# Edge-featured graph attention layers with softmax per destination node

A Trainium2 kernel in raw Bass, and a series of changes to it. Each change is traced through the code, then its result is given.

Edges lie as `T` columns on 128 partitions and are handled in groups of `GT`, blocks of `SB` and super-blocks of `SUP` columns, layer by layer. For each column gpsimd gathers source-node rows from `nf_tab` into one of `RING` `rows` buffers, scalar puts the edge features into the same buffer, and tensor transposes each group and multiplies it by the layer's weights. Scalar and vector turn the results into scores and weighted running sums `U`, which sync stores to `u_tab` and gpsimd gathers back per node into `z`. Vector and tensor then make the next node features `nf`, which gpsimd scatters into `edge_first` for the following layer. Each engine runs its own program, and counting semaphores alone order the engines and the DMAs, with 16 counts for every DMA.

## The inputs

The reference program's inputs, by name, type and shape:

~~~text
x: float32 [3125, 32]
src: int32 [103125]
dst: int32 [103125]
edge_attr_32: float32 [103125, 32]
L0_gnn_W_ni: float32 [3, 32, 128]
L0_gnn_W_nj: float32 [3, 32, 128]
L0_gnn_W_fij: float32 [3, 32, 128]
L0_gnn_W_node: float32 [3, 32, 128]
L0_gnn_attn: float32 [3, 4, 32]
L0_gnn_bias: float32 [3, 128]
~~~

## The kernel

This version passes the check below. Parts that the changes do not touch are left out, as marked.

~~~python
from contextlib import ExitStack
import concourse.bass as bass
from concourse import mybir
F32 = mybir.dt.float32
I32 = mybir.dt.int32
ALU = mybir.AluOpType
ACT = mybir.ActivationFunctionType
AX = mybir.AxisListType
P = 128
GT = 4
SB = 16
SUBS = 3
SUP = SB * SUBS
RING = 3
LEAD = 8
BIG = 1e38
FAR = float(1 << 20)
SLOPE = 0.2
def egat_kernel(nc, x, src, dst, edge_attr, W_ni, W_nj, W_fij, W_node, attn, bias, out):
    N, D = x.shape
    E = src.shape[0]
    L, H, _ = attn.shape
    HD = H * D
    C = D + 1
    K = C + 2 * D
    DST0, EF0 = C, C + D
    NG = -(-E // (P * GT))
    T = NG * GT
    NS = -(-T // SUP)
    NB = -(-T // SB)
    GB = SB // GT
    GS = SUP // GT
    FULL = E // T
    REST = E - FULL * T
    NQ = 125
    NCOL = N // NQ
    M = H + D
    W1 = SB + 1
    CH = C * H
    UR = CH + H
    HALF = [(0, D // 2), (D // 2, C)]
    assert NQ * NCOL == N and HD == P and FULL < P and E < P * T and NB == NS * SUBS
    def sup_w(s):
        return min(SUP, T - s * SUP)
    def sub_w(b):
        return min(SB, T - b * SB)
    def groups_to(q):
        l, s = divmod(q, NS)
        return l * NG + min((s + 1) * GS, NG)
    def scores_to(k):
        l, b = divmod(k, NB)
        return l * NG + min((b + 1) * GB, NG)
    nf_tab = nc.dram_tensor("nf_tab", (N, D), F32, kind="Internal").ap()
    ef_tab = nc.dram_tensor("ef_tab", (P * T, D), F32, kind="Internal").ap()
    edge_first = nc.dram_tensor("edge_first", (P * T, D), F32, kind="Internal").ap()
    u_tab = nc.dram_tensor("u_tab", (P * T, UR), F32, kind="Internal").ap()
    dst_tab = nc.dram_tensor("dst_tab", (P, T), F32, kind="Internal").ap()
    run_tab = nc.dram_tensor("run_tab", (N + 1, 1), F32, kind="Internal").ap()
    FULL16 = FULL // 16 * 16
    whole = [slice(a, b) for a, b in ((0, FULL16), (FULL16, FULL)) if b > a]
    NW = len(whole)
# ... lines 62 to 64 left out
    attr_blk = edge_attr[0:FULL * T, :].rearrange("(p t) d -> p t d", t=T)
    with ExitStack() as ctx:
        def sb(name, shape, dt=F32):
            return ctx.enter_context(nc.sbuf_tensor(name, shape, dt))
        def ps(name, shape):
            return ctx.enter_context(nc.psum_tensor(name, shape, F32))
        def sem(name):
            return ctx.enter_context(nc.semaphore(name))
        rows = [sb(f"rows{s}", [P, SUP * K]) for s in range(RING)]
        rows3 = [r[:, :].rearrange("p (t k) -> p t k", k=K) for r in rows]
        first_st = [sb(f"first_st{s}", [P, SUP * D]) for s in range(2)]
        first3 = [a[:, :].rearrange("p (t d) -> p t d", d=D) for a in first_st]
        ef_st = [sb(f"ef_st{s}", [P, SUP * D]) for s in range(2)]
        ef_st3 = [a[:, :].rearrange("p (t d) -> p t d", d=D) for a in ef_st]
        ef_new = sb("ef_new", [P, 2 * SUP * D])
        U = [sb(f"U{s}", [P, CH * W1]) for s in range(2)]
        mx = [sb(f"mx{s}", [P, H * W1]) for s in range(2)]
        mx3 = [a[:, :].rearrange("p (t h) -> p t h", h=H) for a in mx]
        up = [sb(f"up{s}", [P, SB * UR]) for s in range(2)]
        up3 = [a[:, :].rearrange("p (t c) -> p t c", c=UR) for a in up]
        sc = [sb(f"sc{s}", [P, H * SB]) for s in range(2)]
        sc3 = [a[:, :].rearrange("p (t h) -> p t h", h=H) for a in sc]
        e_dec = [sb(f"e_dec{s}", [P, H * W1]) for s in range(2)]
        ed3 = [a[:, :].rearrange("p (t h) -> p t h", h=H) for a in e_dec]
        e_wt = [sb(f"e_wt{s}", [P, H * SB]) for s in range(2)]
        xT = [sb(f"xT{s}", [P, GT * P]) for s in range(2)]
        f_low2 = sb("f_low", [P, 2 * GT * P])
        f_low = [f_low2[:, y * GT * P:(y + 1) * GT * P] for y in range(2)]
        lr2 = sb("lr", [P, 2 * GT * P])
        lr = [lr2[:, y * GT * P:(y + 1) * GT * P] for y in range(2)]
        src_sb = sb("src_sb", [P, T], I32)
        same = sb("same", [P, T])
        cut = sb("cut", [P, T])
        ident = sb("ident", [P, P])
        nf = sb("nf", [P, NCOL * D])
        nf3 = nf[0:NQ, :].rearrange("q (b d) -> q b d", d=D)
        x_sb = sb("x_sb", [NQ, NCOL * D])
        w_edge = [sb(f"w_edge{l}", [K, HD]) for l in range(L)]
        w_out = [sb(f"w_out{l}", [P, M]) for l in range(L)]
        w_node = [sb(f"w_node{l}", [P, D]) for l in range(L)]
        w_mean = sb("w_mean", [P, L * D])
        first_idx = sb("first_idx", [P, NCOL], I32)
        last_idx = sb("last_idx", [P, NCOL], I32)
        has_edge = sb("has_edge", [P, NCOL])
        d1_idx = sb("d1_idx", [P, 1], I32)
        joined = sb("joined", [P, P])
        apart = sb("apart", [P, P])
        end_get = sb("end_get", [P, 1], I32)
        end_put = sb("end_put", [P, 1], I32)
        nf_d1 = sb("nf_d1", [P, D])
        m_spread = sb("m_spread", [P, H * P])
        jw = sb("jw", [P, H * P])
        jwT = sb("jwT", [P, H * P])
        m_in = sb("m_in", [P, H])
        m_all = sb("m_all", [P, H])
        j_exp = sb("j_exp", [P, 2, H])
        j_wts = sb("j_wts", [P, 2, H])
        u_end = sb("u_end", [P, UR])
        u_in = sb("u_in", [P, CH])
        rden = sb("rden", [P, NCOL * H])
        z = sb("z", [P, NCOL * UR])
        z3 = z[0:NQ, :].rearrange("q (b c) -> q b c", c=UR)
        s_nd = sb("s_nd", [P, NCOL * HD])
        s4 = s_nd[0:NQ, :].rearrange("q (b d h) -> q b d h", h=H, d=D)
        xT_ps2 = ps("xT_ps", [P, 2 * GT * P])
        xT_ps = [xT_ps2[:, y * GT * P:(y + 1) * GT * P] for y in range(2)]
        f_ps = [ps(f"f_ps{s}", [P, GT * P]) for s in range(2)]
        o_ps = ps("o_ps", [P, GT * P])
        wide_ps = ps("wide_ps", [P, 2 * GT * P])
        dbc = [wide_ps[:, y * GT * P:(y + 1) * GT * P] for y in range(2)]
        wts = dbc[0][:, (C - D // 2) * W1:(C - D // 2) * W1 + H * SB]
        n_ps = wide_ps[0:NQ, 0:NCOL * D]
        runs_ps = ps("runs_ps", [P, GT * P])
        same_b = [runs_ps[:, s * SUP:(s + 1) * SUP] for s in range(2)]
        cut_b = [runs_ps[:, (2 + s) * SUP:(3 + s) * SUP] for s in range(2)]
        dcol = up[0][:, 0:T + 1].bitcast(I32)
        dcolf = up[1][:, 0:T + 1]
        xmp = jw[:, 0:P].bitcast(I32)
        first_f, next_f, node_f, part_f = (rden[:, a * NCOL:(a + 1) * NCOL] for a in range(4))
        mean = m_spread[0:NQ, 0:NCOL]
        var = m_spread[0:NQ, NCOL:2 * NCOL]
        xc = U[0][0:NQ, 0:NCOL * D].rearrange("q (b d) -> q b d", d=D)
        xsq = U[1][0:NQ, 0:NCOL * D].rearrange("q (b d) -> q b d", d=D)
        x3 = x_sb[:, :].rearrange("q (b d) -> q b d", d=D)
        below = z[:, 0:NCOL * P].rearrange("q (b p) -> q b p", p=P)
        pt = m_spread[:, 2 * NCOL:2 * NCOL + 8]
        slots = [a[:, c * T:(c + 1) * T] for a, n in
                 ((rows[1], SUP * K // T), (rows[2], SUP * K // T), (ef_new, 2 * SUP * D // T),
                  (U[0], CH * W1 // T), (U[1], CH * W1 // T), (z, NCOL * UR // T),
                  (s_nd, NCOL * HD // T), (f_low2, 1), (lr2, 1)) for c in range(n)]
        assert len(slots) >= NCOL
        zeroed = sem("zeroed")
        made = sem("made")
        dst_in = sem("dst_in")
        src_in = sem("src_in")
        x_in = sem("x_in")
        w_in = sem("w_in")
        w_made = sem("w_made")
        prep = sem("prep")
        lasts_t = sem("lasts_t")
        rooted = sem("rooted")
        dst_out = sem("dst_out")
        chunk_idx = sem("chunk_idx")
        chunk_in = [sem(f"chunk_in{w}") for w in range(5)]
        counted = sem("counted")
        run_out = sem("run_out")
        run_in = sem("run_in")
        run_end_in = sem("run_end_in")
        normed = sem("normed")
        nf_ready = sem("nf_ready")
        tab_out = sem("tab_out")
        first_clear = sem("first_clear")
        first_out = sem("first_out")
        d1_in = sem("d1_in")
        src_rows = [[sem(f"src_rows{s}_{a}") for a in range(GS)] for s in range(RING)]
        ef_in = [sem(f"ef_in{s}") for s in range(2)]
        ef_clear = sem("ef_clear")
        ef_put = sem("ef_put")
        first_in = [sem(f"first_in{s}") for s in range(2)]
        sliced = sem("sliced")
        dst_spread = sem("dst_spread")
        turned = sem("turned")
        xT_ready = sem("xT_ready")
        f_ready = sem("f_ready")
        f_low_ready = sem("f_low_ready")
        lr_ready = sem("lr_ready")
        o_ready = sem("o_ready")
        sc_ready = sem("sc_ready")
        ef_ready = sem("ef_ready")
        ef_out = [sem(f"ef_out{s}") for s in range(2)]
        max_begun = sem("max_begun")
        max_done = sem("max_done")
        expo_done = sem("expo_done")
        wt_ready = sem("wt_ready")
        dbc_ready = sem("dbc_ready")
# ... lines 200 to 212 left out
        u_fixed = sem("u_fixed")
        z_in = [sem(f"z_in{a}") for a in range(3)]
        nd = sem("nd")
        s_turned = sem("s_turned")
        sT_ready = sem("sT_ready")
        n_ready = sem("n_ready")
        x_out = sem("x_out")
        groups = [range(g, min(g + GT, NCOL)) for g in range(0, NCOL, GT)]
        parts = [range(0, 2), range(2, 4), range(4, len(groups))]
        part_cols = [range(groups[p[0]][0], groups[p[-1]][-1] + 1) for p in parts]
        col_part = [a for a, cols in enumerate(part_cols) for _ in cols]
        NPART = len(parts)
        assert part_cols[2][0] * D == GT * P
        JS, NDS = 11, 3 * NPART
        WAVES = 5
        WCOLS = NCOL // WAVES
        DB = NQ
        DSTEP = -(-D // (GS - 3))
        WI = 16 * (5 + H)
        ENDJ = NG + 8
        REST_SUPS = -(-REST // SUP)
        def ef_loads(q):
            if q >= NS:
                return 1
            return NW + 1 if q < REST_SUPS else NW
        def ef_in_count(q):
            return 16 * sum(ef_loads(a) for a in range(q % 2, q + 1, 2))
        def visits(q, a):
            return sum((v % NS) * GS + a < NG for v in range(q % RING, q + 1, RING))
        def carry_of(u, w):
            return u[:, 0:CH * (w + 1)].rearrange("p (c t h) -> p c t h", t=w + 1, h=H)
        def ef_stores_to(q):
            return 16 * (q // 2 + 1)
        with nc.Block() as block:
            @block.sync
            def _(eng):
                def store_nf():
                    eng.dma_start(nf_tab.rearrange("(q b) c -> q (b c)", b=NCOL), nf[0:NQ, :]
                                  ).then_inc(tab_out, 16)
                def load_first(q):
                    s = q % NS
                    if q >= 2:
                        eng.wait_ge(dst_spread, (q - 1) * D)
                    eng.wait_ge(first_out, (q // NS + 1) * 16 * NCOL)
                    eng.dma_start(first_st[q % 2][:, 0:sup_w(s) * D],
                                  first_blk[:, s * SUP * D:(s * SUP + sup_w(s)) * D]
                                  ).then_inc(first_in[q % 2], 16)
                def load_ef(q):
                    l, s = divmod(q, NS)
                    w, to = sup_w(s), ef_st3[q % 2]
                    if q >= 2:
# ... lines 264 to 275 left out
                    else:
                        eng.wait_ge(ef_out[(q - NS) % 2], ef_stores_to(q - NS))
                        eng.dma_start(ef_st[q % 2][:, 0:w * D],
                                      ef_blk[:, s * SUP * D:(s * SUP + w) * D]
                                      ).then_inc(ef_in[q % 2], 16)
                def store_ef(q):
                    s = q % NS
                    w = sup_w(s)
                    eng.wait_ge(ef_ready, groups_to(q))
                    eng.dma_start(ef_blk[:, s * SUP * D:(s * SUP + w) * D],
                                  ef_new[:, (q % 2) * SUP * D:(q % 2 * SUP + w) * D]
                                  ).then_inc(ef_out[q % 2], 16)
                def store_u(k):
                    b = k % NB
                    eng.wait_ge(up_ready, 2 * k + 2)
                    w = sub_w(b)
                    eng.dma_start(u_blk[:, b * SB * UR:(b * SB + w) * UR], up[k % 2][:, 0:w * UR]
                                  ).then_inc(u_out[k % 2], 16)
# ... lines 294 to 305 left out
                for a in whole:
                    eng.dma_start(src_sb[a, :], src2[a, :]).then_inc(src_in, 16)
                eng.dma_start(src_sb[FULL:FULL + 1, 0:REST],
                              src[FULL * T:E].rearrange("(p t) -> p t", p=1)).then_inc(src_in, 16)
                eng.wait_ge(prep, 1)
# ... lines 311 to 337 left out
                for l in range(L):
                    q0, k0 = l * NS, l * NB
                    load_first(q0)
                    load_first(q0 + 1)
                    for s in range(NS):
                        if s and l < L - 1:
                            store_ef(q0 + s - 1)
                        if s + 2 < NS:
                            load_first(q0 + s + 2)
                            load_ef(q0 + s + 2)
                        for b in range(max(SUBS * s - 2, 0), SUBS * s + 1):
                            store_u(k0 + b)
                    if l < L - 1:
                        store_ef(q0 + NS - 1)
                    for b in range(SUBS * (NS - 1) + 1, NB):
                        store_u(k0 + b)
                    if l < L - 1:
                        load_ef(q0 + NS)
                        load_ef(q0 + NS + 1)
                        eng.wait_ge(nf_ready, (l + 2) * NPART)
                        store_nf()
                eng.wait_ge(nf_ready, (L + 1) * NPART + 1)
                eng.dma_start(out.rearrange("(q b) d -> q (b d)", b=NCOL), x_sb[:, :]
                              ).then_inc(x_out, 16)
                eng.wait_ge(x_out, 16)
            @block.gpsimd
            def _(eng):
                eng.iota(jw[:, 0:P].bitcast(I32), pattern=[[1, P]], base=0, channel_multiplier=-1
                         ).then_inc(made, 1)
                eng.iota(first_idx[:, :], pattern=[[1, NCOL]], base=0, channel_multiplier=NCOL
                         ).then_inc(made, 1)
                eng.iota(end_get[:, :], pattern=[[0, 1]], base=0, channel_multiplier=T
                         ).then_inc(made, 1)
                eng.wait_ge(dst_out, 16)
                eng.wait_ge(chunk_idx, 1)
                eng.wait_ge(normed, 9)
                for b in range(NCOL):
                    eng.indirect_dma_start(slots[b], None, dst_tab[:, :],
                                           bass.IndirectOffsetOnAxis(
                                               ap=last_idx[:, b:b + 1], axis=0)
                                           ).then_inc(chunk_in[b // WCOLS], 16)
                def gather_cols(l, cols):
                    for t in cols:
                        q, c = l * NS + t // SUP, t % SUP
                        if c == 0 and q >= RING:
                            eng.wait_ge(prod_done, (q - RING + 1) * SUBS)
                        n = l * NG + t // GT
                        if c % GT == 0 and n >= LEAD:
                            eng.wait_ge(turned, n - LEAD + 1)
                        if t == SUP and l == 0:
                            eng.wait_ge(counted, NCOL)
                        eng.indirect_dma_start(rows[q % RING][:, c * K:c * K + D], None,
                                               nf_tab[:, :],
                                               bass.IndirectOffsetOnAxis(
                                                   ap=src_sb[:, t:t + 1], axis=0)
                                               ).then_inc(src_rows[q % RING][c // GT], 16)
                def scatter_first(l):
                    for b in range(NCOL):
                        if b == part_cols[col_part[b]][0]:
                            eng.wait_ge(nf_ready, l * NPART + (col_part[b] + 1))
                        eng.indirect_dma_start(edge_first[:, :],
                                               bass.IndirectOffsetOnAxis(
                                                   ap=first_idx[:, b:b + 1], axis=0),
                                               nf[:, b * D:(b + 1) * D], None,
                                               bounds_check=P * T - 1, oob_is_err=False
                                               ).then_inc(first_out, 16)
                def gather_d1(l):
                    eng.wait_ge(tab_out, l * 16 + 16)
                    eng.indirect_dma_start(nf_d1[:, :], None, nf_tab[:, :],
                                           bass.IndirectOffsetOnAxis(ap=d1_idx[:, 0:1], axis=0)
                                           ).then_inc(d1_in, 16)
                eng.wait_ge(tab_out, 16)
                eng.wait_ge(src_in, 16 * (NW + 1))
                HEADC = 24
                gather_cols(0, range(HEADC))
                eng.wait_ge(run_out, 32)
                eng.wait_ge(prep, 14)
                eng.indirect_dma_start(m_in[:, 0:1], None, run_tab[:, :],
                                       bass.IndirectOffsetOnAxis(ap=d1_idx[:, 0:1], axis=0)
                                       ).then_inc(run_end_in, 16)
                eng.wait_ge(prep, 28)
                gather_d1(0)
                eng.wait_ge(first_clear, 16 * NS)
                scatter_first(0)
                gather_cols(0, range(HEADC, T))
                for l in range(L):
                    if l:
                        scatter_first(l)
                        gather_d1(l)
                        gather_cols(l, range(T))
                    kk = (l + 1) * NB
                    eng.wait_ge(u_out[0], 16 * ((kk + 1) // 2))
                    eng.wait_ge(u_out[1], 16 * (kk // 2))
                    eng.indirect_dma_start(u_end[:, :], None, u_tab[:, :],
                                           bass.IndirectOffsetOnAxis(ap=end_get[:, 0:1], axis=0)
                                           ).then_inc(end_in, 16)
                    eng.wait_ge(j, l * JS + JS)
                    eng.indirect_dma_start(u_tab[:, :],
                                           bass.IndirectOffsetOnAxis(ap=end_put[:, 0:1], axis=0),
                                           u_end[:, :], None,
                                           bounds_check=P * T - 1, oob_is_err=False
                                           ).then_inc(u_fixed, 16)
                    eng.wait_ge(u_fixed, l * 16 + 16)
                    for b in range(NCOL):
                        eng.indirect_dma_start(z[:, b * UR:(b + 1) * UR], None,
                                               u_tab[:, :],
                                               bass.IndirectOffsetOnAxis(
                                                   ap=last_idx[:, b:b + 1], axis=0)
                                               ).then_inc(z_in[col_part[b]], 16)
            @block.tensor
            def _(eng):
                eng.wait_ge(prep, 3)
                eng.transpose(f_ps[0][:, 0:P], jwT[:, 0:P], ident[:, :]).then_inc(lasts_t, 1)
                for l in range(L):
                    n0 = l * NG
                    def turn(g):
                        n, y = n0 + g, (n0 + g) % 2
                        q, a = l * NS + g // GS, g % GS
                        if a == 0:
                            eng.wait_ge(dst_spread, (q + 1) * D)
                            eng.wait_ge(ef_put, q + 1)
                        eng.wait_ge(src_rows[q % RING][a], visits(q, a) * 16 * GT)
                        if n >= 2:
                            eng.wait_ge(xT_ready, n - 1)
                        else:
                            eng.wait_ge(counted, NCOL)
                        for u in range(GT):
                            mm = eng.transpose(xT_ps[y][0:K, u * P:(u + 1) * P],
                                               rows3[q % RING][:, a * GT + u, :], ident[:, :])
                        mm.then_inc(turned, 1)
                    def edges(g):
                        n, y = n0 + g, (n0 + g) % 2
                        eng.wait_ge(xT_ready, n + 1)
                        if n >= 2:
                            eng.wait_ge(lr_ready, n - 1)
                        eng.matmul(f_ps[y][:, :], w_edge[l][:, :], xT[y][0:K, :],
                                   start=True, stop=True).then_inc(f_ready, 1)
                    def scores(g):
                        n, y = n0 + g, (n0 + g) % 2
                        eng.wait_ge(lr_ready, n + 1)
                        if n:
                            eng.wait_ge(sc_ready, n)
                            eng.wait_ge(ef_ready, min(n, (L - 1) * NG))
                        m = M if l < L - 1 else H
                        for u in range(GT):
                            mm = eng.matmul(o_ps[:, u * m:(u + 1) * m],
                                            lr[y][:, u * P:(u + 1) * P], w_out[l][:, 0:m],
                                            start=True, stop=True)
                        mm.then_inc(o_ready, 1)
                    eng.wait_ge(w_in, L * WI)
                    for g in range(-2, NG):
                        if g + 2 < NG:
                            turn(g + 2)
                        if 0 <= g + 1 < NG:
                            edges(g + 1)
                        if g >= 0:
# ... lines 494 to 513 left out
                    def node_turn(n):
                        for a, p in enumerate(parts):
                            if n == p[0]:
                                eng.wait_ge(nd, l * NDS + 3 * (a + 1))
                        if n >= 2:
                            eng.wait_ge(sT_ready, l * len(groups) + (n - 1))
                        for u, b in enumerate(groups[n]):
                            mm = eng.transpose(xT_ps[n % 2][:, u * DB:(u + 1) * DB],
                                               s_nd[0:NQ, b * HD:(b + 1) * HD],
                                               ident[0:NQ, 0:NQ])
                        mm.then_inc(s_turned, 1)
                    for n in range(len(groups)):
                        if any(n == p[0] for p in parts):
                            node_turn(n)
                        if not any(n == p[-1] for p in parts):
                            node_turn(n + 1)
                        eng.wait_ge(sT_ready, l * len(groups) + (n + 1))
                        for u, b in enumerate(groups[n]):
                            mm = eng.matmul(n_ps[:, b * D:(b + 1) * D],
# ... lines 533 to 537 left out
            def _(eng):
                eng.wait_ge(normed, 6)
                eng.activation(var, var, ACT.Sqrt).then_inc(rooted, 1)
                eng.wait_ge(zeroed, 4)
                for s in range(NS):
                    eng.dma_start(first_blk[:, s * SUP * D:(s * SUP + sup_w(s)) * D],
                                  first_st[0][:, 0:sup_w(s) * D]
                                  ).then_inc(first_clear, 16)
                eng.wait_ge(counted, NCOL)
                for l in range(L):
                    n0 = l * NG
                    def put_ef(s):
                        q, w = l * NS + s, sup_w(s)
                        eng.wait_ge(ef_in[q % 2], ef_in_count(q))
                        if q >= RING:
                            eng.wait_ge(turned, groups_to(q - RING))
                        eng.activation(rows3[q % RING][:, 0:w, EF0:K], ef_st3[q % 2][:, 0:w, :],
                                       ACT.Copy).then_inc(ef_put, 1)
                    def take_xT(g):
                        n, y = n0 + g, (n0 + g) % 2
                        eng.wait_ge(turned, n + 1)
                        if n >= 2:
                            eng.wait_ge(f_ready, n - 1)
                        eng.activation(xT[y][0:K, :], xT_ps[y][0:K, :], ACT.Copy
                                       ).then_inc(xT_ready, 1)
                    def lower(g):
                        n, y = n0 + g, (n0 + g) % 2
                        eng.wait_ge(f_ready, n + 1)
                        if n >= 2:
                            eng.wait_ge(lr_ready, n - 1)
                        eng.activation(f_low[y], f_ps[y][:, :], ACT.Copy, scale=SLOPE
                                       ).then_inc(f_low_ready, 1)
                    def take_scores(g):
                        n = n0 + g
                        k, i = l * NB + g // GB, g % GB
                        q, a = l * NS + g // GS, g % GS
                        m = M if l < L - 1 else H
                        if i == 0 and k >= 2:
                            eng.wait_ge(prod_done, k - 1)
                        eng.wait_ge(o_ready, n + 1)
                        o3 = o_ps[:, 0:GT * m].rearrange("p (t m) -> p t m", m=m)
                        eng.activation(sc3[k % 2][:, i * GT:(i + 1) * GT, :], o3[:, :, 0:H],
                                       ACT.Copy).then_inc(sc_ready, 1)
                        if l < L - 1:
                            if a == 0 and q >= 2:
                                eng.wait_ge(ef_out[q % 2], ef_stores_to(q - 2))
                            c = ((q % 2) * SUP + a * GT) * D
                            eng.activation(ef_new[:, c:c + GT * D]
                                           .rearrange("p (t d) -> p t d", d=D),
                                           o3[:, :, H:M], ACT.Copy).then_inc(ef_ready, 1)
                    def weigh(k):
                        n = H * sub_w(k % NB)
                        eng.wait_ge(expo_done, k * 3 + 3)
                        if k:
                            eng.wait_ge(sums_done, 4 * k - 1)
                        eng.activation(wts[:, 0:n], e_wt[k % 2][:, 0:n], ACT.Exp
                                       ).then_inc(wt_ready, 1)
                    def widen(k, h):
                        if 4 * k + h >= 2:
                            eng.wait_ge(sums_done, 4 * k + h - 1)
                        w, n = sub_w(k % NB) + 1, C - D // 2
                        eng.activation(dbc[h % 2][:, 0:n * w].rearrange("p (c t) -> p c t", t=w),
                                       ed3[k % 2][:, 0:w, h:h + 1].rearrange("p t o -> p o t")
                                       .broadcast_to([P, n, w]),
                                       ACT.Exp).then_inc(dbc_ready, 1)
                    def lay_out(k):
                        s = k % 2
                        if k >= 2:
                            eng.wait_ge(u_out[s], 16 * (k // 2))
                        eng.wait_ge(sums_done, 4 * k + 4)
                        w = sub_w(k % NB)
                        eng.activation(up3[s][:, 0:w, 0:CH].rearrange("p t (c h) -> p t c h", h=H),
                                       carry_of(U[s], w)[:, :, 1:w + 1, :]
                                       .rearrange("p c t h -> p t c h"),
                                       ACT.Copy).then_inc(up_ready, 1)
                        eng.activation(up3[s][:, 0:w, CH:UR], mx3[s][:, 1:w + 1, :],
                                       ACT.Copy).then_inc(up_ready, 1)
                    put_ef(0)
                    for g in range(-2, ENDJ):
                        k, i = l * NB + g // GB - 1, g % GB
                        mine = g >= GB and g // GB - 1 < NB
                        if mine and i == 3:
                            widen(k, 2)
                            widen(k, 3)
                        if g + 2 < NG:
                            take_xT(g + 2)
                        if 0 <= g + 1 < NG - 1:
                            lower(g + 1)
                        if 0 <= g < NG:
                            take_scores(g)
                        if mine and i == 0:
                            weigh(k)
                            widen(k, 0)
                            widen(k, 1)
                        if g + 1 == NG - 1:
                            lower(g + 1)
                        if i == 1 and g >= 2 * GB and g // GB - 2 < NB:
                            lay_out(k - 1)
                        if g >= 0 and g % GS == 2 and g // GS + 1 < NS:
                            put_ef(g // GS + 1)
                    eng.wait_ge(j, l * JS + 3)
                    eng.activation(jw[:, :], jw[:, :], ACT.Exp).then_inc(j_exp1, 1)
                    eng.wait_ge(j, l * JS + 8)
                    eng.activation(j_wts[:, :, :], j_exp[:, :, :], ACT.Exp).then_inc(j_exp2, 1)
                    for n in range(len(groups)):
                        w = len(groups[n]) * DB
                        eng.wait_ge(s_turned, l * len(groups) + (n + 1))
                        if n >= 2:
                            eng.wait_ge(n_ready, l * len(groups) + (n - 1))
                        eng.activation(xT[n % 2][:, 0:w], xT_ps[n % 2][:, 0:w], ACT.Copy
                                       ).then_inc(sT_ready, 1)
            @block.vector
            def _(eng):
                def wide(ap, shape):
                    return ap.broadcast_to(shape)
                eng.memset(dcol, N).then_inc(zeroed, 1)
                eng.memset(src_sb[:, :], 0).then_inc(zeroed, 1)
                eng.wait_ge(zeroed, 2)
                eng.memset(dcol[0:1, 0:1], -1).then_inc(zeroed, 1)
# ... lines 657 to 707 left out
                eng.wait_ge(nf_ready, NPART)
                eng.memset(d1_idx[:, :], 0).then_inc(normed, 1)
                eng.tensor_copy(last_idx[:, :], part_f).then_inc(chunk_idx, 1)
                eng.tensor_tensor(same[:, :], dcolf[:, 1:T + 1], dcolf[:, 0:T], ALU.is_equal
# ... lines 712 to 733 left out
                for b in range(NCOL):
                    if b % WCOLS == 0:
                        eng.wait_ge(chunk_in[b // WCOLS], 16 * WCOLS)
                    if b:
                        eng.wait_ge(counted, b)
# ... lines 739 to 743 left out
                eng.scalar_tensor_tensor(first_f, part_f, float(T), first_f, ALU.mult, ALU.add
                                         ).then_inc(prep, 1)
                eng.tensor_scalar(d1_idx[:, :], dcolf[:, 1:2], 1.0, float(N), ALU.add, ALU.min
                                  ).then_inc(prep, 1)
                eng.tensor_copy(m_in[:, 1:2], end_get[:, :]).then_inc(prep, 1)
# ... lines 749 to 778 left out
                eng.scalar_tensor_tensor(end_put[:, :], m_in[:, 0:1], -1.0, pt[:, 3:4],
                                         ALU.add, ALU.add).then_inc(prep, 1)
                eng.tensor_copy(d1_idx[:, :], m_in[:, 2:3]).then_inc(prep, 1)
                eng.wait_ge(w_in, L * WI)
                for l in range(L):
# ... lines 784 to 786 left out
                for l in range(L):
                    n0, k0, q0 = l * NG, l * NB, l * NS
                    sums0 = k0
                    def slice_b(s):
                        q, w = q0 + s, sup_w(s)
                        if q >= 2:
                            eng.wait_ge(dst_spread, (q - 1) * D)
                            eng.wait_ge(expo_done, 3 * SUBS * (q - 1))
                        eng.tensor_copy(same_b[q % 2][:, 0:w], same[:, s * SUP:s * SUP + w]
                                        ).then_inc(sliced, 1)
                        eng.tensor_copy(cut_b[q % 2][:, 0:w], cut[:, s * SUP:s * SUP + w]
                                        ).then_inc(sliced, 1)
                    def spread_dst(s, ds):
                        q = q0 + s
                        if ds[0] == 0:
                            eng.wait_ge(first_in[q % 2], 16 * (q // 2 + 1))
                            if s == 0:
                                eng.wait_ge(d1_in, l * 16 + 16)
                            else:
                                eng.wait_ge(dst_spread, q * D)
                            if q >= RING:
                                eng.wait_ge(turned, groups_to(q - RING))
                        w = sup_w(s)
                        eng.wait_ge(sliced, 2 * q + 2)
# ... lines 811 to 817 left out
                    def leaky(g):
                        n, y = n0 + g, (n0 + g) % 2
                        eng.wait_ge(f_low_ready, n + 1)
                        if n >= 2:
                            eng.wait_ge(o_ready, n - 1)
                        eng.tensor_tensor(lr[y], f_ps[y][:, :], f_low[y], ALU.max
                                          ).then_inc(lr_ready, 1)
# ... lines 825 to 877 left out
                    def add_up(b, h):
                        k, s, w = k0 + b, (k0 + b) % 2, sub_w(b) + 1
                        uh = U[s][:, 0:CH * w].rearrange("p (x h) -> p h x", h=H)[:, h, :]
                        eng.wait_ge(dbc_ready, 4 * k + h + 1)
                        if h == 0:
                            eng.wait_ge(prod_done, k + 1)
                            eng.wait_ge(carried, k + 1)
                        for c0, c1 in HALF:
                            last = eng.tensor_tensor_scan(
                                uh[:, c0 * w:c1 * w], dbc[h % 2][:, 0:(c1 - c0) * w],
                                uh[:, c0 * w:c1 * w], 0.0, ALU.mult, ALU.add)
                        last.then_inc(sums_done, 1)
# ... lines 890 to 962 left out
                    for a, cols in enumerate(part_cols):
                        c, n = slice(cols[0], cols[-1] + 1), len(cols)
                        eng.wait_ge(z_in[a], (l + 1) * 16 * n)
                        eng.reciprocal(rden3[:, c, :], z3[:, c, HD:HD + H]).then_inc(nd, 1)
                        eng.wait_ge(nd, l * NDS + (3 * a + 1))
# ... lines 968 to 972 left out
                        eng.tensor_tensor(s4[:, c, :, :],
                                          z3[:, c, 0:HD].rearrange("q b (d h) -> q b d h", h=H),
                                          wide(rden3[:, c, :]
                                               .rearrange("q b (o h) -> q b o h", o=1),
                                               [NQ, n, D, H]), ALU.mult).then_inc(nd, 1)
                        eng.wait_ge(n_ready, l * len(groups) + (parts[a][-1] + 1))
                        eng.tensor_copy(nf3[:, c, :],
                                        n_ps[:, c.start * D:c.stop * D]
# ... lines 981 to 984 left out
_INS = ['x', 'src', 'dst', 'edge_attr_32', 'L0_gnn_W_ni', 'L0_gnn_W_nj', 'L0_gnn_W_fij',
        'L0_gnn_W_node', 'L0_gnn_attn', 'L0_gnn_bias']
def kernel(**inputs):
# ... lines 988 to 993 left out
    for name in _INS:
        a = _np.ascontiguousarray(inputs[name])
        arrays[f"in_{name}_dram"] = a
        args.append(nc.dram_tensor(f"in_{name}_dram", a.shape, _mybir.dt.from_np(a.dtype),
                                   kind="ExternalInput").ap())
    args.append(nc.dram_tensor("out_0_dram", inputs['x'].shape, _mybir.dt.float32,
# ... lines 1000 to 1004 left out
~~~

## The check

Each version is built for the chip and then run in the instruction-level simulator with its race detector on. The run must end, and the outputs must be finite and agree with the reference within bounds. A version can fail by a data race (a PSUM bank conflict among them), a semaphore race, a deadlock, NaN or inf, wrong values, a read of memory that it has not written, or a refusal by the build. The simulator fills memory that was never written with NaN and refuses most reads of bytes that still belong to an earlier tile.

## Change 1, to the kernel above

~~~diff
--- before.py
+++ after.py
@@ -12,6 +12,7 @@
 SUBS = 3
 SUP = SB * SUBS
 RING = 3
+QUEUED = 4
 LEAD = 8
 BIG = 1e38
 FAR = float(1 << 20)
@@ -368,10 +369,22 @@
                          ).then_inc(made, 1)
                 eng.iota(end_get[:, :], pattern=[[0, 1]], base=0, channel_multiplier=T
                          ).then_inc(made, 1)
+                def pace(landed, count):
+                    if count > QUEUED:
+                        eng.wait_ge(landed, 16 * (count - QUEUED))
+                def pace_group(l, g):
+                    if g >= 2:
+                        q, a = l * NS + (g - 2) // GS, (g - 2) % GS
+                        eng.wait_ge(src_rows[q % RING][a], visits(q, a) * 16 * GT)
+                    elif g == 1 and l:
+                        eng.wait_ge(d1_in, (l + 1) * 16)
+                    elif l:
+                        eng.wait_ge(first_out, (l + 1) * 16 * NCOL - 32)
                 eng.wait_ge(dst_out, 16)
                 eng.wait_ge(chunk_idx, 1)
                 eng.wait_ge(normed, 9)
                 for b in range(NCOL):
+                    pace(chunk_in[b // WCOLS], b % WCOLS)
                     eng.indirect_dma_start(slots[b], None, dst_tab[:, :],
                                            bass.IndirectOffsetOnAxis(
                                                ap=last_idx[:, b:b + 1], axis=0)
@@ -384,6 +397,8 @@
                         n = l * NG + t // GT
                         if c % GT == 0 and n >= LEAD:
                             eng.wait_ge(turned, n - LEAD + 1)
+                        if c % GT == 0:
+                            pace_group(l, t // GT)
                         if t == SUP and l == 0:
                             eng.wait_ge(counted, NCOL)
                         eng.indirect_dma_start(rows[q % RING][:, c * K:c * K + D], None,
@@ -395,6 +410,7 @@
                     for b in range(NCOL):
                         if b == part_cols[col_part[b]][0]:
                             eng.wait_ge(nf_ready, l * NPART + (col_part[b] + 1))
+                        pace(first_out, l * NCOL + b)
                         eng.indirect_dma_start(edge_first[:, :],
                                                bass.IndirectOffsetOnAxis(
                                                    ap=first_idx[:, b:b + 1], axis=0),
@@ -439,6 +455,9 @@
                                            ).then_inc(u_fixed, 16)
                     eng.wait_ge(u_fixed, l * 16 + 16)
                     for b in range(NCOL):
+                        a, n = col_part[b], b - part_cols[col_part[b]][0]
+                        if n > QUEUED:
+                            eng.wait_ge(z_in[a], 16 * (l * len(part_cols[a]) + n - QUEUED))
                         eng.indirect_dma_start(z[:, b * UR:(b + 1) * UR], None,
                                                u_tab[:, :],
                                                bass.IndirectOffsetOnAxis(
~~~

The change adds waits on gpsimd that hold back indirect DMAs, in `gather_cols`, `scatter_first` and the loops over `slots` and `z`, until earlier ones have landed. Two things are to be checked: whether each partial count awaited on `chunk_in`, `first_out` and `z_in` is well defined with several DMAs in flight, and whether DMAs already issued reach every count awaited in `pace_group`.

`pace(chunk_in[b // WCOLS], b % WCOLS)` emits a wait only for a count above `QUEUED` = 4, so a wave of five columns or fewer has none. `scatter_first(0)` calls `pace(first_out, l * NCOL + b)`. Part 0 spans columns 0 to 7 and within it `nf_ready` is awaited at column 0 only, so columns 0 to 4 issue five scatters with no landing awaited between them. At `b` = 5 gpsimd waits for `first_out` to reach 16 * (5 - 4) = 16.

All five scatters raise `first_out`, up to 80. The Trainium skill's DMA page states that each engine posts its own +1, and that early completions of a later DMA can fill the count of an earlier one. The value 16 may thus come from the first scatter or from parts of several, which is a semaphore race. No buffer rests on this wait, so on a chip only the pacing would be looser.

`pace_group` awaits counts that issued DMAs reach: 64 a visit from a group two back, and `d1_in`. Its `first_out` count and those on `z_in` are partial too, but gpsimd meets them later.

Verdict: it fails with a semaphore race.

Result: the version failed with a semaphore race.

~~~text
SemaphoreRace: Pool (I-984) waits for semaphore $125 first_out >= 16, which can be met by Pool (I-969) (incremented it to 16) and also by Pool (I-981) (incremented it to 80): on hardware the wait may pass after either.
~~~

## Change 2, to the kernel above

~~~diff
--- before.py
+++ after.py
@@ -92,6 +92,7 @@
         f_low = [f_low2[:, y * GT * P:(y + 1) * GT * P] for y in range(2)]
         lr2 = sb("lr", [P, 2 * GT * P])
         lr = [lr2[:, y * GT * P:(y + 1) * GT * P] for y in range(2)]
+        rest = sb("rest", [P, 32])
         src_sb = sb("src_sb", [P, T], I32)
         same = sb("same", [P, T])
         cut = sb("cut", [P, T])
@@ -391,6 +392,7 @@
                                                bass.IndirectOffsetOnAxis(
                                                    ap=src_sb[:, t:t + 1], axis=0)
                                                ).then_inc(src_rows[q % RING][c // GT], 16)
+                        eng.memset(rest[:, :], 0)
                 def scatter_first(l):
                     for b in range(NCOL):
                         if b == part_cols[col_part[b]][0]:
~~~

The change allocates a small SBUF buffer `rest` and has gpsimd clear it with a memset after every gather that `gather_cols` issues. Two things are to be checked: whether `rest` fits in SBUF beside the buffers already allocated, and whether successive memsets of `rest`, which carry no semaphore, are ordered against each other as the race detector requires.

`rest = sb("rest", [P, 32])` takes 32 * 4 = 128 bytes of each partition, in a memory with about 208 KiB usable there. It is a separate tensor, and no other buffer is a view of it. Its size does not decide the matter.

`gather_cols(0, range(HEADC))` issues a gather and `eng.memset(rest[:, :], 0)` for `t` = 0, and then the same pair for `t` = 1. For these columns `q` is 0, `n` is 0 and `t` is not `SUP`, so none of the three waits in the loop is emitted. The memset has no `.then_inc`; the gather's increment of `src_rows` counts landed rows and says nothing of the memset. The earlier waits of gpsimd, through `tab_out` and `src_in`, all precede the first memset.

The Trainium skill's GPSIMD page states that consecutive Pool instructions are not a barrier between the Q7 cores. With no wait or drain of gpsimd between them, the second memset writes all of `rest` with no synchronisation against the first, to the race detector a write-after-write data race. A chip would not be harmed: each core rewrites its own 16 partitions in order, always with zero, and nothing reads `rest`.

Verdict: it fails with a data race.

Result: the version failed with a data race.

~~~text
RaceCondition: Single-core race (core 0)
WRITE(rest) without proper synchronization with prior op WRITE(rest) which is Pool instruction #35, but this WRITE is only synchronized with Pool instructions through #8.
Prior Instruction I-882 :  PL Memset out=[dt.float32@rest_set:[[32, 128], [1, 32]]] mode=Const constant=0 
Current Instruction I-886 :  PL Memset out=[dt.float32@rest_set:[[32, 128], [1, 32]]] mode=Const constant=0 
~~~

## Change 3, to the kernel above

~~~diff
--- before.py
+++ after.py
@@ -12,6 +12,7 @@
 SUBS = 3
 SUP = SB * SUBS
 RING = 3
+QUEUED = 4
 LEAD = 8
 BIG = 1e38
 FAR = float(1 << 20)
@@ -92,6 +93,7 @@
         f_low = [f_low2[:, y * GT * P:(y + 1) * GT * P] for y in range(2)]
         lr2 = sb("lr", [P, 2 * GT * P])
         lr = [lr2[:, y * GT * P:(y + 1) * GT * P] for y in range(2)]
+        rest = sb("rest", [P, 32])
         src_sb = sb("src_sb", [P, T], I32)
         same = sb("same", [P, T])
         cut = sb("cut", [P, T])
@@ -166,6 +168,7 @@
         dst_out = sem("dst_out")
         chunk_idx = sem("chunk_idx")
         chunk_in = [sem(f"chunk_in{w}") for w in range(5)]
+        rested = sem("rested")
         counted = sem("counted")
         run_out = sem("run_out")
         run_in = sem("run_in")
@@ -368,10 +371,22 @@
                          ).then_inc(made, 1)
                 eng.iota(end_get[:, :], pattern=[[0, 1]], base=0, channel_multiplier=T
                          ).then_inc(made, 1)
+                def pace(landed, count):
+                    if count > QUEUED:
+                        eng.wait_ge(landed, 16 * (count - QUEUED))
+                def pace_group(l, g):
+                    if g >= 2:
+                        q, a = l * NS + (g - 2) // GS, (g - 2) % GS
+                        eng.wait_ge(src_rows[q % RING][a], visits(q, a) * 16 * GT)
+                    elif g == 1 and l:
+                        eng.wait_ge(d1_in, (l + 1) * 16)
+                    elif l:
+                        eng.wait_ge(first_out, (l + 1) * 16 * NCOL - 32)
                 eng.wait_ge(dst_out, 16)
                 eng.wait_ge(chunk_idx, 1)
                 eng.wait_ge(normed, 9)
                 for b in range(NCOL):
+                    pace(chunk_in[b // WCOLS], b % WCOLS)
                     eng.indirect_dma_start(slots[b], None, dst_tab[:, :],
                                            bass.IndirectOffsetOnAxis(
                                                ap=last_idx[:, b:b + 1], axis=0)
@@ -384,6 +399,8 @@
                         n = l * NG + t // GT
                         if c % GT == 0 and n >= LEAD:
                             eng.wait_ge(turned, n - LEAD + 1)
+                        if c % GT == 0:
+                            pace_group(l, t // GT)
                         if t == SUP and l == 0:
                             eng.wait_ge(counted, NCOL)
                         eng.indirect_dma_start(rows[q % RING][:, c * K:c * K + D], None,
@@ -395,6 +412,7 @@
                     for b in range(NCOL):
                         if b == part_cols[col_part[b]][0]:
                             eng.wait_ge(nf_ready, l * NPART + (col_part[b] + 1))
+                        pace(first_out, l * NCOL + b)
                         eng.indirect_dma_start(edge_first[:, :],
                                                bass.IndirectOffsetOnAxis(
                                                    ap=first_idx[:, b:b + 1], axis=0),
@@ -439,6 +457,9 @@
                                            ).then_inc(u_fixed, 16)
                     eng.wait_ge(u_fixed, l * 16 + 16)
                     for b in range(NCOL):
+                        a, n = col_part[b], b - part_cols[col_part[b]][0]
+                        if n > QUEUED:
+                            eng.wait_ge(z_in[a], 16 * (l * len(part_cols[a]) + n - QUEUED))
                         eng.indirect_dma_start(z[:, b * UR:(b + 1) * UR], None,
                                                u_tab[:, :],
                                                bass.IndirectOffsetOnAxis(
~~~

The change makes gpsimd wait for earlier indirect DMAs before issuing later ones, through `pace`, `pace_group` and a wait on `z_in`, and declares `rest` and `rested` without using them. Two things are to be checked: whether every count that `pace_group` awaits comes from DMAs already issued, and whether the partial counts awaited on `chunk_in`, `first_out` and `z_in` are determinate with several DMAs in flight.

For `g >= 2`, `pace_group` awaits `visits(q, a) * 16 * GT` on the semaphore of the group two back, whose four gathers gpsimd has issued, so the full count is reached. For later layers, `gather_d1(l)` and `scatter_first(l)` stand before `gather_cols(l, range(T))`, so the counts on `d1_in` and `first_out` are reached as well.

On `chunk_in` a wait needs `b % WCOLS` above `QUEUED` = 4, which a wave of five columns or fewer never gives. In `scatter_first(0)`, `nf_ready` is awaited at column 0 for the whole of columns 0 to 7, so five scatters go out with nothing between them. At `b` = 5, `pace(first_out, l * NCOL + b)` waits for 16 while those five together add 80.

The Trainium skill's DMA page states that a DMA's 16 arrives as one count per engine, and that a later DMA's early counts can satisfy a wait meant for an earlier one. Any of the five can meet this wait, a semaphore race. It guards no data, so a chip would lose only pacing. The partial counts on `z_in` and in `pace_group` share the fault but come later in gpsimd's program.

Verdict: it fails with a semaphore race.

Result: the version failed with a semaphore race.

~~~text
SemaphoreRace: Pool (I-984) waits for semaphore $126 first_out >= 16, which can be met by Pool (I-969) (incremented it to 16) and also by Pool (I-981) (incremented it to 80): on hardware the wait may pass after either.
~~~
